# A change to a kernel

A Trainium2 kernel in raw Bass. Each change is traced through the code before it is run; then its result is given, and at the end why.

## The inputs

From the reference program:

~~~python
kernel_name = 'mk_metaformer_d1_conv_nchw384_r4_bbacc4'
~~~

The reference program's inputs, by name, type and shape:

~~~text
x: float32 [4, 96, 56, 56]
L0_conv_xl: float32 [1]
L0_conv_qkv_w: float32 [288, 96]
L0_conv_proj_w: float32 [96, 96]
L0_conv_proj_b: float32 [96]
L0_ffn_gate_w: float32 [96, 4]
L0_ffn_gate_b: float32 [4]
L0_ffn_w1: float32 [4, 96, 384]
L0_ffn_b1: float32 [4, 384]
L0_ffn_w2: float32 [4, 384, 96]
L0_ffn_b2: float32 [4, 96]
~~~

## The kernel

This version passes the check below. Parts that the changes do not touch are left out, as marked.

~~~python
from contextlib import ExitStack
import numpy as np
import concourse.bass as bass
from concourse import mybir
F32 = mybir.dt.float32
F16 = mybir.dt.float16
I32 = mybir.dt.int32
ALU = mybir.AluOpType
ACT = mybir.ActivationFunctionType
AX = mybir.AxisListType
B, C, H, W = 4, 96, 56, 56
SP = 8
G = H // SP
GP = G + 2
N = G * G
K9 = 3 * GP
PT = 2 * W
TU = SP * W // PT
UT = TU * PT
T = G * TU
IMG = H * W
TOK = B * IMG
HEADS = 8
HD = C // HEADS
HALF = 64
ZONE = 32
GROUPS = HEADS * ZONE // 128
E = 4
HID = 4 * C
CH = HID // 128
# ... lines 31 to 33 left out
NEG = -1.0e30
AW = GP * GP + GP
CE = C + E
XC = CE + 2
NP = GP * GP
XR = C + G
# ... lines 40 to 46 stand in the diff
def constants():
    p = np.arange(128)
# ... lines 49 to 51 left out
    onehot = (cell[:, None] == np.arange(G)[None]).astype(np.float64)
    zone = (p[:, None] // ZONE == np.arange(4)[None]).astype(np.float64)
    order = np.tile(np.arange(E)[None], (128, 1))
    table = np.concatenate([np.eye(128), centre, onehot, zone, order], axis=1)
# ... lines 56 to 58 left out
    cells = ((np.arange(IMG) % W) // SP)[None, :] == np.arange(G)[:, None]
    col = np.tile(np.arange(GP), 3)
    near = np.where(np.abs(col[None] - (np.arange(G) + 1)[:, None]) <= 1, 0.0, NEG)
    near = np.tile(np.concatenate([near, np.zeros((G, E))], axis=1), (1, G))
# ... lines 63 to 65 left out
def build(nc, x, xtok, table, inner, cells, near, ones, wqkv, wproj, bproj, projx, gate_w, gate_b, w1, b1, w2, b2, out):
    with ExitStack() as ctx:
        def sb(name, shape, dt=F32):
            return ctx.enter_context(nc.sbuf_tensor(name, shape, dt))
        def sem(name):
            return ctx.enter_context(nc.semaphore(name))
        tab = sb("tab", [128, table.shape[1]])
        at = [0]
# ... lines 74 to 76 left out
        ident = cut(128)
        centring = cut(C)[0:C, :]
        onehot, zone_of, order = cut(G)[0:PT, :], cut(4), cut(E)[0:PT, :]
# ... lines 80 to 85 stand in the diff
        gate_st = sb("gate_st", [C, E])
        gate_c = sb("gate_c", [C, E])
# ... lines 88 to 93 left out
        b2_hl = sb("b2_hl", [128, E * C], F16)
        b2_low = sb("b2_low", [1, E * C], F16)
        xt = sb("xt", [PT, B, T, XC])
        xch = sb("xch", [XR, IMG])
        st1 = sb("st1", [PT, T, 6])
# ... lines 99 to 105 stand in the diff
        rstd2 = sb("rstd2", [PT, T])
# ... lines 107 to 114 stand in the diff
        affs = sb("affs", [PT, 3, T])
        aff16 = sb("aff16", [PT, T, 3 * ZONE], F16)
# ... lines 117 to 120 left out
        qm = sb("qm", [128, GROUPS, 4, HALF])
        kk = sb("kk", [128, GROUPS, N])
# ... lines 123 to 128 stand in the diff
        aoT = sb("aoT", [CB, AW])
        so = sb("so", [3 * ZONE, G, CE], F16)
# ... lines 131 to 133 left out
        gl = sb("gl", [PT, 2, T, E])
        gs = sb("gs", [PT, 3, T])
# ... lines 136 to 151 stand in the diff
        stage = h32[:].rearrange("p i c n -> p (i c n)")
        w1_st = stage[0:CB, 0:E * HID]
        w2_st = stage[:, E * HID:E * HID + E * CH * C]
        ps = ctx.enter_context(nc.psum_tensor("ps", [128, 8, BANK], F32))
        names = """
            tab_in small_in gatew_in weights_in near_in cells_in xa_in0 xa_in1 xa_in2 xa_in3
            xb_in0 xb_in1 xb_in2 xb_in3
# ... lines 159 to 165 stand in the diff
        S = {n: sem(n) for n in names}
        Y, SIDE = 6, 7
# ... lines 168 to 189 stand in the diff
                return None
            part, parts = entry[3:5] or (0, 1)
            return (b + entry[0], entry[1], entry[2]), part, parts
# ... lines 193 to 201 stand in the diff
                    if read_at(b, slot, half):
                        visits.append((read_at(b, slot, half), SIDE))
        number = {v: n for n, (v, _) in enumerate(visits)}
        bank_of = {v: bank for v, bank in visits}
        def place(v):
            return ps[:, bank_of[v], :]
        def reader_of(v):
            return "side_" + READER[v[1]]
        def reads_up_to(v):
            return sum(reader_of(u) == reader_of(v) for u, _ in visits[0:number[v] + 1])
# ... lines 212 to 214 left out
        def last_before_slots(bank):
            return [u for u, where in visits[0:len(BEFORE)] if where == bank][-1]
# ... lines 217 to 224 left out
        def _(sp):
            def load_tokens(b):
                for part, t0, t1 in (("a", 0, T // 2), ("b", T // 2, T)):
# ... lines 228 to 239 stand in the diff
            sp.dma_start(aoT[C:CB, :], inner).then_inc(S["near_in"], 16)
            load_tokens(2)
            sp.wait_ge(S["side_done"], number[(0, "LOG", 3)] + 1)
            load_channels(1)
            load_tokens(3)
            sp.wait_ge(S["weights_set"], 1)
# ... lines 246 to 256 left out
        def _(pool):
# ... lines 258 to 272 left out
            def tokens_low(b, r):
                pool.wait_ge(S["xs_ready"], b * G + r + 1)
                pool.wait_ge(S["xhi_ready"], b * G + r + 1)
                rows = slice(r * TU, (r + 1) * TU)
                pool.tensor_tensor(x16[:, rows, 1, :], xs[:, rows, :], x16[:, rows, 0, :], ALU.subtract
                                   ).then_inc(S["xlo_ready"], 1)
# ... lines 279 to 281 left out
            for b in range(B):
                for slot in range(SLOTS):
# ... lines 284 to 298 stand in the diff
                act.dma_start(dst, src).then_inc(S[name], 16)
            act.wait_ge(S["zeros_set"], 1)
            act.activation(scrap[:, 1:2], scrap[:, 0:1], ACT.Exp)
            act.wait_ge(S["xch_in"], 16)
            for dst, src in ((w1_st[0:C, :], w1), (w1_st[C:CB, :], b1), (w2_st, w2), (b2_st[:], b2)):
                act.dma_start(dst, src).then_inc(S["weights_in"], 16)
            def opened(v):
                act.wait_ge(S["side_done"], number[v] + 1)
                return place(v)
            def split_weights():
                act.wait_ge(S["weights_in"], 64)
                act.activation(w1_hi[:], w1_st, ACT.Copy, scale=WS).then_inc(S["w_hi"], 1)
# ... lines 311 to 324 stand in the diff
                act.wait_ge(S["shifted"], 2 * b + k + 1)
                act.activation(aff[:, t0:t1, :], aff[:, t0:t1, :], ACT.Exp).then_inc(S["exp_ready"], 1)
            def affinities_high(b):
                act.wait_ge(S["aff_ready"], 2 * b + 2)
                if b > 0:
                    act.wait_ge(S["side_done"], number[(b - 1, "AFT", 3)] + 1)
# ... lines 331 to 338 left out
                         ).then_inc(S["side_act"], 1)
            def super_turned(b):
# ... lines 341 to 349 stand in the diff
            def heads_turned(b):
                bank = opened((b, "HET", 0))
                act.copy(aoT[0:C, 0:GP * GP].rearrange("p (i j) -> p i j", j=GP)[:, 1:G + 1, 1:G + 1],
                         bank[0:C, 0:N].rearrange("p (i j) -> p i j", j=G)).then_inc(S["side_act"], 1)
            def projected(b, k):
                rows = project_rows(k)
# ... lines 356 to 361 left out
            def tokens_high(b, r):
                act.wait_ge(S["xs_ready"], b * G + r + 1)
                if b > 0:
                    act.wait_ge(S["xlo_ready"], (b - 1) * G + r + 1)
                    act.wait_ge(S["side_done"], number[(b - 1, "TRN", r)] + 1)
                rows = slice(r * TU, (r + 1) * TU)
                act.copy(x16[:, rows, 0, :], xs[:, rows, :]).then_inc(S["xhi_ready"], 1)
            def tokens_turned(b, r):
                bank = opened((b, "TRN", r))
                if r == 0 and b >= 2:
# ... lines 372 to 384 stand in the diff
                    super_turned(b)
                elif kind == "PRT":
# ... lines 387 to 393 left out
            def hidden_high(i):
# ... lines 395 to 400 left out
                act.activation(hh[:, i % 3, :, 0:UT], z, ACT.Gelu, scale=1.0 / WS).then_inc(S["hh_ready"], 1)
            def hidden_full(i):
                z = ps[:, CH * (i % 2):CH * (i % 2) + CH, 0:UT]
                if i < 2:
                    act.wait_ge(S["weights_set"], 1)
# ... lines 406 to 431 stand in the diff
            tokens_turned(0, 1)
            hidden_high(1)
            hidden_full(1)
            for i in range(ALL):
# ... lines 436 to 440 left out
                    hidden_high(i + 2)
                    hidden_full(i + 2)
# ... lines 443 to 459 stand in the diff
            class Steps:
                def __init__(self, name):
                    self.sem, self.n = S[name], 0
                def mark(self, ins):
                    ins.then_inc(self.sem, 1)
                    self.n += 1
                def settle(self):
                    dve.wait_ge(self.sem, self.n)
                def link(self, ins):
                    self.mark(ins)
                    self.settle()
            n1, n2 = Steps("norm1_step"), Steps("norm2_step")
            at, gt, wt = Steps("attn_step"), Steps("gate_step"), Steps("weights_step")
            def opened(v):
                dve.wait_ge(S["side_done"], number[v] + 1)
# ... lines 475 to 489 stand in the diff
                s.mark(dve.scalar_tensor_tensor(out=m[:, 2, :], in0=m[:, 0, :], scalar=0.25, in1=m[:, 0, :],
                                                op0=ALU.mult, op1=ALU.mult))
                s.link(dve.tensor_scalar(m[:, 1, :], m[:, 1, :], 1.0 / C, eps, ALU.mult, ALU.add))
                return dve.tensor_tensor(m[:, 3, :], m[:, 2, :], m[:, 1, :], ALU.add)
            def statistics(b, t0, t1):
                for part, first, last in (("a", 0, T // 2), ("b", T // 2, T)):
                    if t0 < last and t1 > first:
                        dve.wait_ge(S[f"x{part}_in{b}"], 16)
# ... lines 498 to 508 stand in the diff
                n1.mark(dve.tensor_scalar(rc[:, b, :], rstd, float(C) ** -0.5 / (SP * SP), None, ALU.mult))
            def cell_weights(b):
# ... lines 511 to 523 stand in the diff
                    dve.wait_ge(S["aff_ready"], 2 * b)
                    dve.wait_ge(S["affr_ready"], 2 * b)
                z = opened((b, "LOG", k))[0:PT, 0:(t1 - t0) * NLOG].rearrange("p (t n) -> p t n", n=NLOG)
                n1.mark(dve.tensor_tensor(aff[:, t0:t1, :], z[:, :, 0:K9], per_token(rc[:, b, t0:t1], K9), ALU.mult))
                dve.tensor_copy(xt[:, b, t0:t1, C:CE], z[:, :, K9:NLOG]).then_inc(S["side_dve"], 1)
# ... lines 529 to 564 left out
            def queries(b):
# ... lines 566 to 571 left out
                dve.tensor_copy(vT[:, :, 0:HD], bank[0:N, 2 * GROUPS * N:2 * GROUPS * N + C].rearrange(
                    "n (h d) -> n h d", d=HD)).then_inc(S["side_dve"], 1)
            def shift_scores(b):
                bank = opened((b, "SCO", 0))
                z = bank[:, 0:4 * N].rearrange("p (h n) -> p h n", h=4)
# ... lines 577 to 582 stand in the diff
                at.link(dve.reciprocal(arec[:], heads[:, :, HD]))
                dve.tensor_tensor(ao[:].rearrange("n (h d) -> n h d", d=HD), heads[:, :, 0:HD],
                                  arec[:].unsqueeze(2).to_broadcast([N, HEADS, HD]), ALU.mult
                                  ).then_inc(S["side_dve"], 1)
            def projected(b, k):
                rows = project_rows(k)
# ... lines 589 to 599 left out
            def pixel_statistics(b, r):
                dve.wait_ge(S["side_dve"], reads_up_to((b, "PIX", r)))
                for t in range(r * TU, (r + 1) * TU):
                    ins = dve.bn_stats(st2[:, t, :], xt[:, b, t, 0:C])
                n2.mark(ins)
            def pixel_variance(b):
                n2.settle()
                n2.mark(dve.tensor_tensor(mom2[:, 4, :], st2[:, :, 1], st2[:, :, 4], ALU.add))
                n2.link(variance(n2, st2, mom2, 1e-5))
# ... lines 609 to 615 stand in the diff
                dve.wait_ge(S["norm_ready"], b + 1)
                if b > 0:
                    dve.wait_ge(S["xhi_ready"], (b - 1) * G + r + 1)
                    dve.wait_ge(S["xlo_ready"], (b - 1) * G + r + 1)
                for t in range(r * TU, (r + 1) * TU):
                    ins = dve.tensor_scalar(xs[:, t, :], xt[:, b, t, 0:C], rstd2[:, t:t + 1], mr[:, t:t + 1], ALU.mult,
# ... lines 622 to 625 left out
            def gate_logits(b):
# ... lines 627 to 631 left out
                gt.link(dve.tensor_tensor(g, g, gate_bb[0:PT, :].unsqueeze(1).to_broadcast([PT, T, E]), ALU.add))
                gt.link(dve.tensor_reduce(gs[:, 0, :], g, AX.X, ALU.max))
# ... lines 634 to 653 stand in the diff
                gt.link(dve.reciprocal(gs[:, 2, :], gs[:, 2, :]))
                dve.scalar_tensor_tensor(out=g, in0=g, scalar=1.0 / WS, in1=over_experts(gs[:, 2, :]), op0=ALU.mult,
                                         op1=ALU.mult).then_inc(S["gate_ready"], 1)
            def split_weights():
                dve.wait_ge(S["weights_in"], 64)
                dve.wait_ge(S["w_hi"], 3)
                for hi, lo, src in ((w1_hi[:], w1_lo[:], w1_st), (b2_hl[0:1, :], b2_low[:], b2_st[:]),
                                    (w2_hi[:].rearrange("p a c -> p (a c)"),
                                     w2_lo[:].rearrange("p a c -> p (a c)"), w2_st)):
# ... lines 663 to 673 stand in the diff
                    super_normalised(b)
# ... lines 675 to 691 left out
            def add_expert(i):
# ... lines 693 to 695 left out
                if slot == 0:
                    dve.wait_ge(S["gate_ready"], b + 1)
                if i > 0:
                    dve.wait_ge(S["sum_done"], i)
                for j in range(TU):
                    t = r * TU + j
                    ins = dve.scalar_tensor_tensor(out=xt[:, b, t, 0:C], in0=ps[0:PT, Y, j * C:(j + 1) * C],
# ... lines 703 to 722 stand in the diff
            dve.tensor_copy(gd[:, :, :, 3], order.unsqueeze(1).to_broadcast([PT, T, E]))
# ... lines 724 to 731 left out
            affinity_weights(0, 0)
# ... lines 733 to 768 stand in the diff
                if first and READER[first[1]] == "dve":
# ... lines 770 to 773 left out
                    side_read(second)
# ... lines 775 to 812 stand in the diff
            def bank(v):
                u = before_in_bank(v)
                if u is not None:
                    pe.wait_ge(S[reader_of(u)], reads_up_to(u))
# ... lines 817 to 836 stand in the diff
                    pe.wait_ge(S["side_act"], reads_up_to((b, "CEN", 0)))
                    pe.wait_ge(S["xch_in"], 16 * (b + 1))
                o = bank((b, "LOG", k))
                for t in range(t0, t1):
                    ins = pe.matmul(o[0:PT, (t - t0) * NLOG:(t - t0 + 1) * NLOG], xch[:, t * PT:(t + 1) * PT],
                                    sfw[:, t // TU, :], start=True, stop=True)
                ins.then_inc(S["side_done"], 1)
# ... lines 844 to 920 left out
            def turn_tokens(b, r):
# ... lines 922 to 924 left out
                for half in range(2):
                    for j in range(TU):
                        c0 = (half * UT + j * PT) // 2
                        ins = pe.transpose(o[0:C, c0:c0 + PT // 2].bitcast(F16), x16[:, r * TU + j, half, :],
                                           ident16[0:PT, 0:PT])
                ins.then_inc(S["side_done"], 1)
# ... lines 931 to 939 stand in the diff
                    sum_super(b, part, parts)
                elif kind == "AFT":
                    turn_affinities(b, k)
                elif kind == "SUPT":
                    turn_super_back(b)
                elif kind == "QKV":
                    queries(b)
                elif kind == "SCO":
                    scores(b)
                elif kind == "PRT":
                    turn_probabilities(b)
                elif kind == "HEA":
                    heads(b)
                elif kind == "HET":
                    turn_heads(b)
                elif kind == "PRO":
                    project(b, k)
                elif kind == "PIX":
                    pixels(b, k)
                elif kind == "TRN":
                    turn_tokens(b, k)
# ... lines 961 to 973 left out
            def second_layer(i):
# ... lines 975 to 987 left out
                for j in range(TU):
                    for c in range(CH):
                        ins = pe.matmul(y[:, j, :], hl[:, i % 2, c, j * PT:j * PT + 128], w2_hi[:, e * CH + c, :],
                                        start=False, stop=(j == TU - 1 and c == CH - 1), skip_group_check=True)
                ins.then_inc(S["y_done"], 1)
            def keep_busy(n):
# ... lines 994 to 1005 stand in the diff
                    pe.matmul(ps[0:CB, 1, 0:E], projx_sb[:], gate_c[:], start=True, stop=True
                              ).then_inc(S["gatew_done"], 1)
                    pe.wait_ge(S["gatew_set"], 2)
                    pe.wait_ge(S["cells_in"], 32)
                    pe.wait_ge(S["ident16_set"], 1)
                if v == (0, "QKV", 0):
                    pe.wait_ge(S["near_in"], 16)
# ... lines 1013 to 1039 stand in the diff
                    side(*side_at(b, slot, 0))
                if i + 2 < ALL:
# ... lines 1042 to 1051 left out
    table, inner, cells, near, ones = constants()
# ... lines 1053 to 1083 left out
~~~

## The check

Each version is built for the chip and then run in the instruction-level simulator with its race detector on. The run must end, and the outputs must be finite and agree with the reference within bounds. A version can fail by a data race, a semaphore race, a deadlock, NaN or inf, wrong values, a read of memory that it has not written, or a refusal by the build. The simulator fills memory that was never written with NaN and refuses most reads of bytes that still belong to an earlier tile.

## Change 1, to the kernel above

~~~diff
--- before.py
+++ after.py
@@ -40,7 +40,7 @@
 NLOG = K9 + E
 HALF_T = (0, 16, T)
 QUARTER_T = (0, 8, 16, 22, T)
-NORMAL = {0: 2, 4: 3, 9: 4, 12: 5, 16: 6}
+NORMAL = {0: 2, 3: 3, 8: 4, 13: 5, 17: 6}
 SLOTS = G * E
 ALL = B * SLOTS
 FW = UT + 128 - PT
@@ -80,6 +80,7 @@
         ident16 = sb("ident16", [128, 128], F16)
         ones16 = sb("ones16", [128, 128], F16)
         scrap = sb("scrap", [1, 2])
+        spare = sb("spare", [1, 1])
         wqkv_sb = sb("wqkv_sb", [C, 2 * HEADS * ZONE + C])
         wproj_sb = sb("wproj_sb", [CB, CE])
         projx_sb = sb("projx_sb", [C, CB])
@@ -99,7 +100,7 @@
         mom1 = sb("mom1", [PT, 4, T])
         rstd1 = sb("rstd1", [PT, B, T])
         rc = sb("rc", [PT, B, T])
-        cellw = sb("cellw", [PT, G * (TU * N + G)])
+        cellw = sb("cellw", [PT, T, G])
         affr = sb("affr", [PT, G * (TU * NP + GP)])
         st2 = sb("st2", [PT, T, 6])
         mom2 = sb("mom2", [PT, 5, T])
@@ -107,8 +108,7 @@
         mr = sb("mr", [PT, T])
         newt = sb("newt", [PT, 2, T])
         seed = sb("seed", [PT, T], I32)
-        sg = sb("sg", [N, C])
-        sgm = sb("sgm", [N, 1])
+        sg = sb("sg", [C, NP])
         sfw = sb("sfw", [XR, G, NLOG])
         aff = sb("aff", [PT, T, K9])
         affn = sb("affn", [PT, T, K9])
@@ -123,6 +123,7 @@
         vT = sb("vT", [N, HEADS, HD + 1])
         peak = sb("peak", [128, 4])
         prob = sb("prob", [128, 4, N])
+        pden = sb("pden", [128, 4, N])
         probT = sb("probT", [N, 4, 128])
         arec = sb("arec", [N, HEADS])
         ao = sb("ao", [N, C])
@@ -136,16 +137,13 @@
         gw = sb("gw", [PT, T, 3 * 7])
         gd = sb("gd", [PT, T, E, 4])
         ga = sb("ga", [PT, T, E])
+        ge = sb("ge", [PT, T, E])
+        gden = sb("gden", [PT, T, E])
         h32 = sb("h32", [128, 2, CH, UT])
         hh = sb("hh", [128, 3, CH, FW], F16)
         hl = sb("hl", [128, 2, CH, FW], F16)
-        def cell_weight(t):
-            return cellw[:, t * N:(t + 1) * N]
         def super_weight(t):
             return affr[:, t * NP:(t + 1) * NP]
-        def own_cells():
-            return cellw[:].rearrange("p (r q) -> p r q", r=G)[:, :, 0:TU * N].rearrange(
-                "p r (j k) -> p r j k", j=TU)[:, :, :, 0:G]
         def own_super(r0, r1):
             return affr[:].rearrange("p (r q) -> p r q", r=G)[:, r0:r1, 0:TU * NP].rearrange(
                 "p r (j k) -> p r j k", j=TU)[:, :, :, 0:K9]
@@ -159,7 +157,7 @@
             xch_in b2_moved out_stored
             ones_in zeros_set pool_set ident16_set gatew_done gatew_set w_hi weights_set
             cell_ready shifted exp_ready scale_ready aff_ready affr_ready
-            aff_hi aff_lo prob_ready so_hi so_mid norm_ready xs_ready xhi_ready xlo_ready
+            aff_hi aff_lo prob_tanh prob_ready so_hi so_mid norm_ready xs_ready xhi_ready xlo_ready
             gate_shifted gate_exp gate_ready
             side_done side_act side_dve z_done hh_ready h_ready hl_ready y_done sum_done
             norm1_step norm2_step attn_step gate_step weights_step""".split()
@@ -168,22 +166,25 @@
         IDLE = 2
         READER = {"SF": "dve", "CEN": "act", "LOG": "dve", "SFT": "dve", "AFT": "act", "SUPT": "act", "QKV": "dve",
                   "SCO": "dve", "PRT": "act", "HEA": "dve", "HET": "act", "PRO": "dve", "PIX": "dve", "TRN": "act"}
-        BEFORE = ([(0, "SF", 0), (0, "CEN", 0), (0, "LOG", 0), (0, "LOG", 1), (0, "LOG", 2), (0, "LOG", 3),
-                   (0, "SFT", 0), (0, "AFT", 0), (0, "SUPT", 0), (0, "AFT", 1), (0, "QKV", 0), (0, "AFT", 2),
-                   (0, "SCO", 0), (0, "AFT", 3), (0, "PRT", 0), (0, "HEA", 0), (0, "HET", 0), (0, "PRO", 0),
-                   (0, "PRO", 1)] + [(0, "PIX", r) for r in range(G)] + [(1, "SF", 0), (1, "CEN", 0), (0, "TRN", 0)])
-        BETWEEN = [(0, "TRN", 1)] + [(1, "LOG", k) for k in range(4)]
-        TABLE = {(1, 0): (2, "SF", 0, 0, 4), (1, 1): (2, "SF", 0, 1, 4), (2, 0): (2, "SF", 0, 2, 4),
-                 (2, 1): (2, "SF", 0, 3, 4), (3, 0): (2, "CEN", 0), (3, 1): (0, "TRN", 2),
-                 (4, 0): (1, "SFT", 0, 0, 4), (4, 1): (1, "SFT", 0, 1, 4), (5, 0): (1, "SFT", 0, 2, 4),
-                 (5, 1): (1, "SFT", 0, 3, 4), (6, 0): (1, "SUPT", 0), (6, 1): (1, "AFT", 0), (7, 0): (1, "QKV", 0),
-                 (7, 1): (1, "AFT", 1), (8, 0): (1, "SCO", 0), (8, 1): (0, "TRN", 3), (9, 0): (1, "AFT", 2),
-                 (9, 1): (1, "PRT", 0), (10, 0): (1, "HEA", 0), (10, 1): (1, "AFT", 3), (11, 0): (1, "HET", 0),
-                 (11, 1): (1, "PRO", 0), (12, 0): (1, "PRO", 1), (12, 1): (0, "TRN", 4), (13, 0): (1, "PIX", 0),
-                 (14, 0): (1, "PIX", 1), (15, 0): (1, "PIX", 2), (15, 1): (0, "TRN", 5), (16, 0): (1, "PIX", 3),
-                 (17, 0): (1, "PIX", 4), (18, 0): (1, "PIX", 5), (18, 1): (2, "LOG", 0), (19, 0): (1, "PIX", 6),
-                 (19, 1): (2, "LOG", 1), (20, 0): (2, "LOG", 2), (20, 1): (0, "TRN", 6), (21, 0): (2, "LOG", 3),
-                 (24, 0): (1, "TRN", 0), (26, 0): (1, "TRN", 1)}
+        BEFORE = ([(0, "SF", k) for k in range(4)] + [(0, "CEN", 0)] + [(0, "LOG", k) for k in range(4)]
+                  + [(0, "SFT", 0), (0, "AFT", 0), (0, "SUPT", 0), (0, "AFT", 1), (0, "QKV", 0), (0, "AFT", 2),
+                     (0, "SCO", 0), (0, "AFT", 3), (0, "PRT", 0), (0, "HEA", 0), (0, "HET", 0), (0, "PRO", 0),
+                     (0, "PRO", 1)]
+                  + [(0, "PIX", 0), (1, "SF", 0), (0, "PIX", 1), (1, "SF", 1), (0, "PIX", 2), (1, "SF", 2),
+                     (0, "PIX", 3), (1, "SF", 3), (0, "PIX", 4), (0, "PIX", 5), (0, "PIX", 6), (1, "CEN", 0)]
+                  + [(1, "LOG", k) for k in range(4)] + [(0, "TRN", 0)])
+        BETWEEN = [(0, "TRN", 1)]
+        TABLE = {(2, 0): (0, "TRN", 2), (5, 0): (0, "TRN", 3),
+                 (6, 0): (1, "SFT", 0, 0, 4), (6, 1): (1, "SFT", 0, 1, 4), (7, 0): (1, "SFT", 0, 2, 4),
+                 (7, 1): (1, "SFT", 0, 3, 4), (8, 0): (1, "SUPT", 0), (8, 1): (1, "QKV", 0), (9, 0): (1, "SCO", 0),
+                 (9, 1): (1, "AFT", 0), (10, 0): (1, "AFT", 1), (10, 1): (0, "TRN", 4), (11, 0): (1, "PRT", 0),
+                 (11, 1): (1, "HEA", 0), (12, 0): (1, "HET", 0), (12, 1): (1, "PRO", 0), (13, 0): (1, "PRO", 1),
+                 (13, 1): (1, "AFT", 2), (14, 0): (1, "AFT", 3),
+                 (15, 0): (1, "PIX", 0), (15, 1): (2, "SF", 0), (16, 0): (1, "PIX", 1), (16, 1): (2, "SF", 1),
+                 (17, 0): (1, "PIX", 2), (17, 1): (0, "TRN", 5), (18, 0): (1, "PIX", 3), (18, 1): (2, "SF", 2),
+                 (19, 0): (1, "PIX", 4), (19, 1): (2, "SF", 3), (20, 0): (1, "PIX", 5), (20, 1): (2, "CEN", 0),
+                 (21, 0): (1, "PIX", 6), (21, 1): (0, "TRN", 6), (22, 0): (2, "LOG", 0), (22, 1): (2, "LOG", 1),
+                 (23, 0): (2, "LOG", 2), (23, 1): (2, "LOG", 3), (25, 0): (1, "TRN", 0), (27, 0): (1, "TRN", 1)}
         def side_at(b, slot, half):
             entry = TABLE.get((slot, half))
             if entry is None or b + entry[0] >= B:
@@ -193,9 +194,9 @@
         def read_at(b, slot, half):
             entry = side_at(b, slot, half)
             return entry[0] if entry and entry[1] == entry[2] - 1 else None
-        ROTATE = (SIDE, 5, 4)
-        visits = [(v, Y if v[1] in ("SF", "SFT") else ROTATE[n % 3]) for n, v in enumerate(BEFORE)]
-        visits += [(v, (SIDE, Y)[n % 2]) for n, v in enumerate(BETWEEN)]
+        ROTATE = (SIDE, Y, 5, 4, 3)
+        visits = [(v, ROTATE[n % 5]) for n, v in enumerate(BEFORE)]
+        visits += [(v, SIDE) for v in BETWEEN]
         for b in range(B):
             for slot in range(SLOTS):
                 for half in range(2):
@@ -228,12 +229,7 @@
                     sp.dma_start(xt[:, b, t0:t1, :], xtok[:, b, t0:t1, :]).then_inc(S[f"x{part}_in{b}"], 16)
             def load_channels(b):
                 sp.dma_start(xch[0:C, :], x[:, b * IMG:(b + 1) * IMG]).then_inc(S["xch_in"], 16)
-            for dst, src, name in (
-                    (tab[:], table, "tab_in"), (gate_st[:], gate_w, "gatew_in"), (projx_sb[:], projx, "gatew_in")):
-                sp.dma_start(dst, src).then_inc(S[name], 16)
             load_tokens(0)
-            for dst, src in ((sfw[C:XR, :, :].rearrange("p r n -> p (r n)"), near), (xch[C:XR, :], cells)):
-                sp.dma_start(dst, src).then_inc(S["cells_in"], 16)
             load_channels(0)
             load_tokens(1)
             sp.wait_ge(S["pool_set"], 2)
@@ -284,15 +280,17 @@
                     if slot in NORMAL:
                         tokens_low(b, NORMAL[slot])
                     if b + 1 < B:
-                        if slot == 2:
+                        if slot == 4:
                             affinities_scaled(b + 1)
-                        if slot == 3:
+                        if slot == 6:
                             affinities_low(b + 1)
-                        if slot in (22, 23):
-                            tokens_low(b + 1, slot - 22)
+                        if slot in (23, 24):
+                            tokens_low(b + 1, slot - 23)
         @block.scalar
         def _(act):
             for dst, src, name in (
+                    (tab[:], table, "tab_in"), (gate_st[:], gate_w, "gatew_in"), (projx_sb[:], projx, "gatew_in"),
+                    (sfw[C:XR, :, :].rearrange("p r n -> p (r n)"), near, "cells_in"), (xch[C:XR, :], cells, "cells_in"),
                     (wproj_sb[0:C, 0:C], wproj, "small_in"), (wproj_sb[C:CB, 0:C], bproj, "small_in"),
                     (wqkv_sb[:], wqkv, "small_in"), (gate_bb[:], gate_b.to_broadcast([128, E]), "small_in"),
                     (xhl[C:CB, :, :, :].rearrange("p i h n -> p (i h n)"), ones, "ones_in")):
@@ -311,14 +309,11 @@
                 act.activation(w2_hi[:].rearrange("p a c -> p (a c)"), w2_st, ACT.Copy, scale=WS
                                ).then_inc(S["w_hi"], 1)
                 act.activation(b2_hl[0:1, :], b2_st[:], ACT.Copy, scale=WS).then_inc(S["w_hi"], 1)
-            def cells_turned(b):
+            def cells_centred(b):
                 bank = opened((b, "CEN", 0))
-                if b == 0:
-                    act.wait_ge(S["zeros_set"], 5)
                 for i in range(3):
-                    r0, r1 = max(0, 1 - i), min(G, G + 1 - i)
-                    ins = act.copy(sfw[0:C, r0:r1, i * GP + 1:i * GP + 1 + G],
-                                   bank[0:C, (r0 + i - 1) * G:(r1 + i - 1) * G].rearrange("p (r j) -> p r j", j=G))
+                    ins = act.copy(sfw[0:C, :, i * GP:(i + 1) * GP],
+                                   bank[0:C, i * GP:(i + G) * GP].rearrange("p (r j) -> p r j", j=GP))
                 ins.then_inc(S["side_act"], 1)
             def affinity_exponentials(b, k):
                 t0, t1 = half_tiles(k)
@@ -341,9 +336,9 @@
                 bank = opened((b, "SUPT", 0))
                 act.copy(sfn[:].rearrange("p (i j) -> p i j", j=G), bank[0:C, 0:NP].rearrange("p (i j) -> p i j", j=GP)[
                     :, 1:G + 1, 1:G + 1]).then_inc(S["side_act"], 1)
-            def attention_exponentials(b):
+            def attention_tanh(b):
                 act.wait_ge(S["side_dve"], reads_up_to((b, "SCO", 0)))
-                act.activation(prob[:], prob[:], ACT.Exp, scale=float(HD) ** -0.5).then_inc(S["prob_ready"], 1)
+                act.activation(prob[:], prob[:], ACT.Tanh, scale=0.5 * float(HD) ** -0.5).then_inc(S["prob_tanh"], 1)
             def probabilities_turned(b):
                 bank = opened((b, "PRT", 0))
                 act.copy(probT[:].rearrange("n h m -> n (h m)"), bank[0:N, :]).then_inc(S["side_act"], 1)
@@ -372,13 +367,15 @@
                     act.wait_ge(S["z_done"], (b - 1) * SLOTS)
                 act.copy(xhl[0:C, b % 2, :, r * UT:(r + 1) * UT],
                          bank[0:C, 0:UT].bitcast(F16).rearrange("p (h n) -> p h n", h=2)).then_inc(S["side_act"], 1)
-            def gate_exponentials(b):
+            def gate_tanh(b):
                 act.wait_ge(S["gate_shifted"], b + 1)
-                act.activation(gl[:, b % 2, :, :], gl[:, b % 2, :, :], ACT.Exp).then_inc(S["gate_exp"], 1)
+                if b > 0:
+                    act.wait_ge(S["gate_ready"], b)
+                act.activation(ge[:], gl[:, b % 2, :, :], ACT.Tanh, scale=0.5).then_inc(S["gate_exp"], 1)
             def side_read(v):
                 b, kind, k = v
                 if kind == "CEN":
-                    cells_turned(b)
+                    cells_centred(b)
                 elif kind == "AFT":
                     affinities_turned(b, k)
                 elif kind == "SUPT":
@@ -406,26 +403,26 @@
                 else:
                     act.wait_ge(S["hl_ready"], i - 1)
                 act.activation(h32[:, i % 2, :, :], z, ACT.Gelu, scale=1.0 / WS).then_inc(S["h_ready"], 1)
-            cells_turned(0)
+            cells_centred(0)
+            split_weights()
             affinity_exponentials(0, 0)
             affinity_exponentials(0, 1)
+            act.activation(scrap[:, 1:2], scrap[:, 0:1], ACT.Gelu)
             affinities_high(0)
-            split_weights()
             affinities_turned(0, 0)
             super_turned(0)
             affinities_turned(0, 1)
             affinities_turned(0, 2)
+            attention_tanh(0)
             affinities_turned(0, 3)
-            attention_exponentials(0)
             probabilities_turned(0)
             heads_turned(0)
             projected(0, 0)
             projected(0, 1)
-            cells_turned(1)
             tokens_high(0, 0)
-            gate_exponentials(0)
-            act.activation(scrap[:, 1:2], scrap[:, 0:1], ACT.Gelu)
+            cells_centred(1)
             tokens_turned(0, 0)
+            gate_tanh(0)
             tokens_high(0, 1)
             hidden_high(0)
             hidden_full(0)
@@ -443,17 +440,17 @@
                 if slot in NORMAL:
                     tokens_high(b, NORMAL[slot])
                 if b + 1 < B:
-                    if slot == 1:
+                    if slot == 2:
                         affinity_exponentials(b + 1, 0)
                         affinity_exponentials(b + 1, 1)
-                    if slot == 3:
+                    if slot == 5:
                         affinities_high(b + 1)
-                    if slot == 8:
-                        attention_exponentials(b + 1)
-                    if slot == 22:
+                    if slot == 9:
+                        attention_tanh(b + 1)
+                    if slot == 23:
                         tokens_high(b + 1, 0)
-                    if slot == 23:
-                        gate_exponentials(b + 1)
+                        gate_tanh(b + 1)
+                    if slot == 24:
                         tokens_high(b + 1, 1)
         @block.vector
         def _(dve):
@@ -475,15 +472,15 @@
                 return place(v)
             def per_token(v, n):
                 return v.unsqueeze(2).to_broadcast([PT, v.shape[1], n])
-            def newton(s, y, v):
+            def newton_begin(s, y, v):
                 s.link(dve.tensor_scalar(seed[:], v.bitcast(I32), 1, None, ALU.logical_shift_right))
                 s.link(dve.tensor_scalar(y.bitcast(I32), seed[:], -1, 0x5f3759df, ALU.mult, ALU.add))
-                for _ in range(3):
-                    s.link(dve.tensor_tensor(newt[:, 0, :], y, y, ALU.mult))
-                    s.link(dve.scalar_tensor_tensor(out=newt[:, 1, :], in0=newt[:, 0, :], scalar=-0.5, in1=v,
-                                                    op0=ALU.mult, op1=ALU.mult))
-                    s.link(dve.scalar_tensor_tensor(out=y, in0=newt[:, 1, :], scalar=1.5, in1=y, op0=ALU.add,
-                                                    op1=ALU.mult))
+            def newton_step(s, y, v):
+                s.link(dve.tensor_tensor(newt[:, 0, :], y, y, ALU.mult))
+                s.link(dve.scalar_tensor_tensor(out=newt[:, 1, :], in0=newt[:, 0, :], scalar=-0.5, in1=v, op0=ALU.mult,
+                                                op1=ALU.mult))
+                s.link(dve.scalar_tensor_tensor(out=y, in0=newt[:, 1, :], scalar=1.5, in1=y, op0=ALU.add,
+                                                op1=ALU.mult))
             def variance(s, st, m, eps):
                 s.mark(dve.tensor_tensor(m[:, 0, :], st[:, :, 1], st[:, :, 4], ALU.subtract))
                 s.link(dve.tensor_tensor(m[:, 1, :], st[:, :, 2], st[:, :, 5], ALU.add))
@@ -498,11 +495,15 @@
                 for t in range(t0, t1):
                     ins = dve.bn_stats(st1[:, t, :], xt[:, b, t, 0:C])
                 n1.mark(ins)
-            def deviation(b):
-                rstd = rstd1[:, b, :]
+            def deviation_begin(b):
                 n1.settle()
                 n1.link(variance(n1, st1, mom1, 1e-6))
-                newton(n1, rstd, mom1[:, 3, :])
+                newton_begin(n1, rstd1[:, b, :], mom1[:, 3, :])
+                newton_step(n1, rstd1[:, b, :], mom1[:, 3, :])
+            def deviation_end(b):
+                rstd = rstd1[:, b, :]
+                newton_step(n1, rstd, mom1[:, 3, :])
+                newton_step(n1, rstd, mom1[:, 3, :])
                 n1.mark(dve.tensor_tensor(xt[:, b, :, CE], mom1[:, 3, :], rstd, ALU.mult))
                 n1.mark(dve.scalar_tensor_tensor(out=xt[:, b, :, CE + 1], in0=st1[:, :, 1], scalar=-1.0,
                                                  in1=st1[:, :, 4], op0=ALU.mult, op1=ALU.subtract))
@@ -511,13 +512,14 @@
                 n1.settle()
                 if b == 0:
                     dve.wait_ge(S["tab_in"], 16)
-                dve.tensor_tensor(own_cells(), rstd1[:, b, :].rearrange("p (r j) -> p r j", r=G).unsqueeze(3).to_broadcast(
-                    [PT, G, TU, G]), onehot.unsqueeze(1).unsqueeze(1).to_broadcast([PT, G, TU, G]), ALU.mult
-                                  ).then_inc(S["cell_ready"], 1)
-            def cells_summed(b):
-                bank = opened((b, "SF", 0))
-                at.link(dve.tensor_scalar(sgm[:], bank[0:N, CE + 1:CE + 2], 0.5, None, ALU.mult))
-                dve.tensor_scalar(sg[:], bank[0:N, 0:C], sgm[:], None, ALU.add).then_inc(S["side_dve"], 1)
+                dve.tensor_tensor(cellw[:], per_token(rstd1[:, b, :], G), onehot.unsqueeze(1).to_broadcast([PT, T, G]),
+                                  ALU.mult).then_inc(S["cell_ready"], 1)
+            def cells_summed(b, k):
+                bank = opened((b, "SF", k))
+                rows = slice(1 + 2 * k, 1 + min(G, 2 * k + 2))
+                dve.tensor_copy(sg[:].rearrange("p (i j) -> p i j", j=GP)[:, rows, 1:G + 1],
+                                bank[0:C, 0:G * (rows.stop - rows.start)].rearrange("p (i j) -> p i j", j=G)
+                                ).then_inc(S["side_dve"], 1)
             def logits(b, k):
                 t0, t1 = QUARTER_T[k], QUARTER_T[k + 1]
                 if b > 0 and k == 0:
@@ -577,6 +579,12 @@
                 at.link(dve.tensor_reduce(peak[:], z, AX.X, ALU.max))
                 dve.tensor_tensor(prob[:], z, peak[:].unsqueeze(2).to_broadcast([128, 4, N]), ALU.subtract
                                   ).then_inc(S["side_dve"], 1)
+            def attention_weights(b):
+                dve.wait_ge(S["prob_tanh"], b + 1)
+                at.link(dve.tensor_scalar(pden[:], prob[:], -1.0, 1.0, ALU.mult, ALU.add))
+                at.link(dve.reciprocal(pden[:], pden[:]))
+                dve.scalar_tensor_tensor(out=prob[:], in0=prob[:], scalar=1.0, in1=pden[:], op0=ALU.add, op1=ALU.mult
+                                         ).then_inc(S["prob_ready"], 1)
             def finish_heads(b):
                 bank = opened((b, "HEA", 0))
                 heads = bank[0:N, 0:HEADS * (HD + 1)].rearrange("n (h d) -> n h d", d=HD + 1)
@@ -609,7 +617,9 @@
             def pixel_deviation(b):
                 if b > 0:
                     dve.wait_ge(S["xs_ready"], b * G)
-                newton(n2, rstd2[:], mom2[:, 3, :])
+                newton_begin(n2, rstd2[:], mom2[:, 3, :])
+                for _ in range(3):
+                    newton_step(n2, rstd2[:], mom2[:, 3, :])
                 dve.scalar_tensor_tensor(out=mr[:], in0=mom2[:, 4, :], scalar=-0.5, in1=rstd2[:], op0=ALU.mult,
                                          op1=ALU.mult).then_inc(S["norm_ready"], 1)
             def normalise(b, r):
@@ -634,20 +644,28 @@
                 dve.tensor_tensor(g, g, over_experts(gs[:, 0, :]), ALU.subtract).then_inc(S["gate_shifted"], 1)
             def gate_ranks(b):
                 g = gl[:, b % 2, :, :]
-                dve.wait_ge(S["gate_exp"], b + 1)
+                dve.wait_ge(S["gate_shifted"], b + 1)
                 for d in range(1, E):
                     ins = dve.tensor_tensor(gw[:, :, (d - 1) * 7 + 3:(d - 1) * 7 + 3 + E - d], g[:, :, d:E],
                                             g[:, :, 0:E - d], ALU.is_gt)
-                gt.mark(ins)
-                gt.link(dve.tensor_reduce(gs[:, 1, :], g, AX.X, ALU.add))
+                gt.link(ins)
                 gt.link(dve.tensor_tensor(
-                    gd[:, :, :, 0:3], gw[:].rearrange("p t (d l) -> p t d l", l=7)[:, :, :, 3:7].rearrange("p t d e -> p t e d"),
+                    gd[:, :, :, 0:3],
+                    gw[:].rearrange("p t (d l) -> p t d l", l=7)[:, :, :, 3:7].rearrange("p t d e -> p t e d"),
                     gw[:, :, 2:20].rearrange("p t (d l) -> p t d l", l=6)[:, :, :, 0:E].rearrange("p t d e -> p t e d"),
                     ALU.subtract))
-                gt.link(dve.tensor_reduce(ga[:], gd[:], AX.X, ALU.add))
+                gt.mark(dve.tensor_reduce(ga[:], gd[:], AX.X, ALU.add))
+            def gate_exponentials(b):
+                dve.wait_ge(S["gate_exp"], b + 1)
+                gt.link(dve.tensor_scalar(gden[:], ge[:], -1.0, 1.0, ALU.mult, ALU.add))
+                gt.link(dve.reciprocal(gden[:], gden[:]))
+                gt.link(dve.scalar_tensor_tensor(out=ge[:], in0=ge[:], scalar=1.0, in1=gden[:], op0=ALU.add,
+                                                 op1=ALU.mult))
+                gt.mark(dve.tensor_reduce(gs[:, 1, :], ge[:], AX.X, ALU.add))
             def gate_weights(b):
                 g = gl[:, b % 2, :, :]
-                gt.link(dve.scalar_tensor_tensor(out=g, in0=ga[:], scalar=1.5, in1=g, op0=ALU.is_lt, op1=ALU.mult))
+                gt.settle()
+                gt.link(dve.scalar_tensor_tensor(out=g, in0=ga[:], scalar=1.5, in1=ge[:], op0=ALU.is_lt, op1=ALU.mult))
                 gt.link(dve.tensor_reduce(gs[:, 2, :], g, AX.X, ALU.add))
                 gt.link(dve.scalar_tensor_tensor(out=gs[:, 2, :], in0=gs[:, 1, :], scalar=1e-9, in1=gs[:, 2, :],
                                                  op0=ALU.mult, op1=ALU.add))
@@ -663,11 +681,11 @@
                     wt.mark(dve.scalar_tensor_tensor(out=lo, in0=src, scalar=WS, in1=hi, op0=ALU.mult,
                                                      op1=ALU.subtract))
                 wt.settle()
-                dve.memset(scrap[:, 0:1], 0.0).then_inc(S["weights_set"], 1)
+                dve.memset(spare[:], 0.0).then_inc(S["weights_set"], 1)
             def side_read(v):
                 b, kind, k = v
                 if kind == "SF":
-                    cells_summed(b)
+                    cells_summed(b, k)
                 elif kind == "LOG":
                     logits(b, k)
                 elif kind == "SFT":
@@ -703,20 +721,22 @@
                                                    scalar=gl[:, b % 2, t, e:e + 1], in1=xt[:, b, t, 0:C], op0=ALU.mult,
                                                    op1=ALU.add)
                 ins.then_inc(S["sum_done"], 1)
-            for n, what in enumerate((scrap[:], cellw[:], b2_hl[:], affr[:], sfw[0:C, :, :])):
+            for n, what in enumerate((scrap[:], sg[:], b2_hl[:], affr[:])):
                 dve.memset(what, 0.0).then_inc(S["zeros_set"], 1)
-            dve.wait_ge(S["zeros_set"], 5)
+            dve.wait_ge(S["zeros_set"], 4)
             statistics(0, 0, T // 2)
             statistics(0, T // 2, T)
-            deviation(0)
+            deviation_begin(0)
+            deviation_end(0)
             cell_weights(0)
+            for k in range(4):
+                cells_summed(0, k)
             dve.tensor_copy(ident16[:], ident).then_inc(S["ident16_set"], 1)
             dve.wait_ge(S["gatew_done"], 1)
             dve.tensor_copy(gate_c[:], ps[0:C, 0, 0:E]).then_inc(S["gatew_set"], 1)
             dve.wait_ge(S["gatew_set"], 1)
             dve.tensor_copy(sfw[0:C, :, K9:NLOG], gate_c[:].unsqueeze(1).to_broadcast([C, G, E])
                             ).then_inc(S["gatew_set"], 1)
-            cells_summed(0)
             dve.wait_ge(S["gatew_done"], 2)
             dve.wait_ge(S["small_in"], 64)
             dve.tensor_copy(wproj_sb[:, C:CE], ps[0:CB, 1, 0:E]).then_inc(S["gatew_set"], 1)
@@ -733,36 +753,37 @@
             affinity_sums(0, 1)
             affinities_scaled_first(1)
             affinity_weights(0, 1)
-            statistics(1, 0, 7)
+            split_weights()
             super_normalised(0)
-            split_weights()
+            statistics(1, 0, 16)
             dve.wait_ge(S["pool_set"], 4)
             queries(0)
-            statistics(1, 7, 11)
+            statistics(1, 16, 21)
             shift_scores(0)
-            statistics(1, 11, 21)
+            attention_weights(0)
+            statistics(1, 21, T)
+            deviation_begin(1)
             finish_heads(0)
-            statistics(1, 21, T)
+            deviation_end(1)
             projected(0, 0)
             projected(0, 1)
-            deviation(1)
             cell_weights(1)
             for r in range(G):
                 add_pixels(0, r)
+                if r < 4:
+                    cells_summed(1, r)
                 pixel_statistics(0, r)
             pixel_variance(0)
             pixel_deviation(0)
             normalise(0, 0)
             gate_logits(0)
             normalise(0, 1)
-            cells_summed(1)
+            for k in range(4):
+                logits(1, k)
             gate_ranks(0)
+            gate_exponentials(0)
             gate_weights(0)
             low_part(0)
-            for k in range(4):
-                logits(1, k)
-            statistics(2, 0, T)
-            deviation(2)
             for i in range(ALL):
                 b, slot = divmod(i, SLOTS)
                 first, second = read_at(b, slot, 0), read_at(b, slot, 1)
@@ -775,38 +796,44 @@
                 if slot in NORMAL:
                     normalise(b, NORMAL[slot])
                 if b + 1 < B:
-                    if slot == 0:
+                    if slot == 1:
                         affinity_shift(0)
-                    if slot == 1:
+                    if slot == 2:
                         affinity_shift(1)
-                    if slot == 2:
+                    if slot == 4:
                         affinity_sums(b + 1, 0)
                         affinity_sums(b + 1, 1)
-                    if slot == 3:
+                    if slot == 5:
                         affinity_weights(b + 1, 0)
                         affinity_weights(b + 1, 1)
-                    if 13 <= slot <= 19:
-                        pixel_statistics(b + 1, slot - 13)
-                    if slot == 20:
+                    if slot == 10:
+                        attention_weights(b + 1)
+                    if 15 <= slot <= 21:
+                        pixel_statistics(b + 1, slot - 15)
+                    if slot == 22:
                         pixel_variance(b + 1)
                         pixel_deviation(b + 1)
-                    if slot == 21:
+                    if slot == 23:
                         normalise(b + 1, 0)
-                    if slot == 22:
                         gate_logits(b + 1)
-                    if slot == 23:
+                    if slot == 24:
                         normalise(b + 1, 1)
                     if slot == 25:
+                        gate_exponentials(b + 1)
+                    if slot == 26:
                         gate_ranks(b + 1)
-                    if slot == 26:
+                    if slot == 27:
                         gate_weights(b + 1)
                 if b + 2 < B:
-                    if slot == 0:
+                    if slot in (6, 7):
+                        statistics(b + 2, 8 * (slot - 6), 8 * (slot - 5))
+                    if slot in (9, 11):
+                        statistics(b + 2, 16 + 3 * (slot - 9), 16 + 3 * (slot - 7))
+                    if slot == 12:
+                        deviation_begin(b + 2)
+                    if slot == 14:
+                        deviation_end(b + 2)
                         cell_weights(b + 2)
-                if b == 0 and 5 <= slot <= 11:
-                    statistics(3, 4 * (slot - 5), 4 * (slot - 4))
-                if b == 0 and slot == 12:
-                    deviation(3)
                 add_expert(i)
         @block.tensor
         def _(pe):
@@ -817,20 +844,21 @@
                 return place(v)
             def share(n, part, parts):
                 return range(n * part // parts, n * (part + 1) // parts)
-            def sum_cells(b, part, parts):
-                v = (b, "SF", 0)
-                if part == 0:
+            def sum_cells(b, k):
+                if k == 0:
                     pe.wait_ge(S["cell_ready"], b + 1)
-                    bank(v)
-                for t in share(T, part, parts):
-                    ins = pe.matmul(place(v)[0:N, 0:XC], cell_weight(t), xt[:, b, t, :], start=(t == 0), stop=(t == T - 1),
-                                    skip_group_check=True)
-                if part == parts - 1:
-                    ins.then_inc(S["side_done"], 1)
-            def turn_cells(b):
-                pe.wait_ge(S["side_dve"], reads_up_to((b, "SF", 0)))
+                o = bank((b, "SF", k))
+                for r in range(2 * k, min(G, 2 * k + 2)):
+                    c0 = (r - 2 * k) * G
+                    for j in range(TU):
+                        t = r * TU + j
+                        ins = pe.matmul(o[0:C, c0:c0 + G], xt[:, b, t, 0:C], cellw[:, t, :], start=(j == 0),
+                                        stop=(j == TU - 1))
+                ins.then_inc(S["side_done"], 1)
+            def centre_cells(b):
+                pe.wait_ge(S["side_dve"], reads_up_to((b, "SF", 3)))
                 o = bank((b, "CEN", 0))
-                pe.transpose(o[0:C, 0:N], sg[:], ident[0:N, 0:N]).then_inc(S["side_done"], 1)
+                pe.matmul(o[0:C, 0:NP], centring, sg[:], start=True, stop=True).then_inc(S["side_done"], 1)
             def logits(b, k):
                 t0, t1 = QUARTER_T[k], QUARTER_T[k + 1]
                 if k == 0:
@@ -931,9 +959,9 @@
             def side(v, part=0, parts=1):
                 b, kind, k = v
                 if kind == "SF":
-                    sum_cells(b, part, parts)
+                    sum_cells(b, k)
                 elif kind == "CEN":
-                    turn_cells(b)
+                    centre_cells(b)
                 elif kind == "LOG":
                     logits(b, k)
                 elif kind == "SFT":
@@ -994,12 +1022,12 @@
                 for _ in range(n):
                     pe.matmul(ps[:, IDLE, 0:TU * C], ones16[:], ones16[:, 0:C].unsqueeze(1).to_broadcast([128, TU, C]),
                               start=True, stop=True)
+            pe.wait_ge(S["pool_set"], 1)
+            keep_busy(62)
             pe.wait_ge(S["tab_in"], 16)
             pe.wait_ge(S["gatew_in"], 32)
             pe.matmul(ps[0:C, 0, 0:E], centring, gate_st[:], start=True, stop=True).then_inc(S["gatew_done"], 1)
-            pe.wait_ge(S["zeros_set"], 5)
-            pe.wait_ge(S["pool_set"], 1)
-            keep_busy(44)
+            pe.wait_ge(S["zeros_set"], 4)
             for v in BEFORE:
                 if v == (0, "LOG", 0):
                     pe.wait_ge(S["gatew_set"], 1)
@@ -1013,27 +1041,19 @@
                     pe.wait_ge(S["small_in"], 64)
                     pe.wait_ge(S["gatew_set"], 3)
                     pe.wait_ge(S["pool_set"], 7)
-                if v[1] == "PIX":
-                    side(v)
-                    side((1, "SF", 0), v[2], G)
-                elif v == (1, "CEN", 0):
-                    keep_busy(24)
-                    side(v)
-                elif v != (1, "SF", 0):
-                    side(v)
+                side(v)
                 if v[1] in ("SUPT", "QKV", "SCO", "PRT", "HEA", "HET"):
                     keep_busy(3)
             pe.wait_ge(S["weights_set"], 1)
             pe.wait_ge(S["b2_moved"], 16)
             pe.wait_ge(S["ones_in"], 16)
             first_layer(0)
-            for where in (4, 5):
+            for where in (3, 4, 5):
                 pe.wait_ge(S[reader_of(last_before_slots(where))], reads_up_to(last_before_slots(where)))
             first_layer(1)
             for v in BETWEEN:
                 side(v)
-            for v in [u for u in BETWEEN if bank_of[u] == Y]:
-                pe.wait_ge(S[reader_of(v)], reads_up_to(v))
+            pe.wait_ge(S[reader_of(last_before_slots(Y))], reads_up_to(last_before_slots(Y)))
             for i in range(ALL):
                 b, slot = divmod(i, SLOTS)
                 if side_at(b, slot, 0):
~~~

### Trace

1. The diff, hunk by hunk.
 - `NORMAL` slots move.
 - `spare`, `pden`, `ge`, `gden` are new; `cellw` becomes [PT,T,G]; `sg` becomes [C,NP]; `sgm` and two helpers go.
 - Semaphore `prob_tanh` is added.
 - `BEFORE`, `BETWEEN`, `TABLE` and `ROTATE` (banks 7,6,5,4,3) are rewritten.
 - SP's tab, gate, near and cells loads move to the ACT queue. Pool slots shift.
 - ACT: `cells_centred`, tanh in place of two exps, `split_weights` earlier, slots shifted.
 - DVE: newton split, `cells_summed(b, k)`, `attention_weights`, gate split, `zeros_set` 5 to 4, `sfw` memset dropped, slots shifted.
 - PE: `sum_cells(b, k)`, `centre_cells`, warm-up order and waits.

2. Constants: G=7, GP=9, NP=81, K9=27, T=28, TU=4, SLOTS=28, CH=3. `cellw` shrinks from 7*(196+7)=1421 floats to 196. `pden` adds 196, `ge` and `gden` 112 each, `spare` one; `sg` goes from 96 to 81. SBUF use falls.

3. Cell sums. For k=0, r=0,1 write columns 0:7 and 7:14; for k=3 only r=6 writes 0:7. Does the second group's `start=True` harm the first? The Trainium skill's PSUM page says the bits are cleared and the data kept, and group r=0 is finished by then. `cells_summed` uses rows 1:3 for k=0 and 7:8 for k=3, widths 14 and 7, which match. The border of `sg` is zero from its memset, followed by `dve.wait_ge(S["zeros_set"], 4)`.

4. Is the mean still removed? Formerly the CE+1 column (minus twice the mean) was added at 0.5. Now `pe.matmul(o[0:C, 0:NP], centring, sg[:]...)` applies the matrix that already centres `gate_st`. Zero border columns stay zero. The definition of `centre` is left out, but its name and use agree.

5. `sfw` lost its memset: is each byte written? `cells_centred` copies columns i*9:(i+1)*9 for i=0..2, all 7 rows, from bank columns i*9:(i+7)*9; i=2 gives 18:81, inside 81. Columns 27:31 come from the `gate_c` broadcast, and rows C:XR from the `near` DMA. Covered. PE waits `gatew_set` 2 and `cells_in` 32 before LOG(0,0), and `side_act` for CEN.

6. The removed ACT wait on `zeros_set` 5 also protected `b2_hl`, memset by DVE and then written by ACT's `split_weights`. `cells_centred(0)` comes first and opens on `side_done` 5, which PE raises only after `pe.wait_ge(S["zeros_set"], 4)`. The order is transitive. Omitted lines were not altered, and none printed waits for 5.

7. `sg` and `cellw` are single buffers. `cell_weights(1)` follows `cells_summed(0, 3)`, which waited for SF's matmuls. `cell_weights(2)` at slot 14 follows SF(1,3)'s read, and `cell_weights(3)` follows SF(2,3) at slot 19 of b=0. `sg` for b=1 is rewritten after DVE passed LOG(0,·), later on PE than CEN(0). SF(2,0) at slot 15 follows `logits(1, 3)`, also past CEN(1). PE's read of `xt` is ordered through `cell_ready`, raised after DVE waited for the token DMAs. Both are closed by the `side_done` counts.

8. Reader order. `reads_up_to` needs each reader to follow the visits.
 - DVE warm-up: SF0..3, LOG0..3, SFT, QKV, SCO, HEA, PRO0, PRO1, then PIX0, SF(1,0), ... PIX3, SF(1,3), PIX4..6, LOG(1,0..3). `if r < 4: cells_summed(1, r)` after `add_pixels` fits.
 - ACT: CEN0, AFT0, SUPT, AFT1, AFT2, AFT3, PRT, HET, CEN1, TRN(0,0), TRN(0,1). This fits, with `attention_tanh(0)` between AFT2 and AFT3, waiting only for SCO's read.

9. Banks. `BEFORE` holds 9+13+12+4+1=39 visits. The last five, n=34..38, use banks 3,7,6,5,4. `first_layer(1)` writes 3,4,5 and now waits for all three; Y=6 waits on `last_before_slots(Y)`; bank 7 goes through `bank(v)`. Are banks 0..2 free for `first_layer(0)`? The gate reads there are behind `gatew_set` 3, and `keep_busy` is PE's own. No collision.

10. Could the warm-up lock? ACT `tokens_high(0, 0)` precedes `cells_centred(1)` and needs `normalise(0, 0)`, which on DVE comes after the PIX and SF(1, 0..3) reads. PE reaches CEN(1) after SF(1,3). DVE's `logits(1, k)` comes after `normalise(0, 1)` and before gate work; `gate_tanh(0)` waits `gate_shifted` from `gate_logits(0)`, earlier still. DVE `split_weights` waits `w_hi` 3; ACT raises it before its exponentials. LOG(1) needs `xch_in` 32, loaded after LOG(0,3). No cycle.

11. Slots. Shift 1,2; ACT exp 2; sums 4; pool scale 4; weights 5; high part 5; low part 6; SFT 6,7; SUPT (8,0); QKV (8,1). QKV needs ACT's same-slot half-0 read, which the old HET/PRO pair at slot 11 also required, so that dependence direction is met by the unchanged loop. SCO (9,0), tanh 9, weights 10, PRT (11,0), HEA (11,1), HET (12,0): each producer precedes. AFT2 and AFT3 end at 14, PIX0 is at 15. TRN5 at 17 precedes `first_layer` of slot 20, issued at 18; TRN6 at 21 precedes slot 24's, issued at 22. TRN(b+1,0) at 25 precedes issue at 26.

12. Statistics for b+2: 0:8, 8:16, 16:22, 22:28; complete. `deviation_begin` at 12 and `deviation_end` at 14 share `newt` and `seed` with `pixel_deviation` at 22, so there is no overlap, and `link` settles each step. In warm-up `deviation_end(1)` ends before `pixel_deviation(0)`. `normalise(b, 6)` at slot 17 precedes `rstd2`'s rewrite at 22.

13. Tanh form: exp(x)=(1+tanh(x/2))/(1-tanh(x/2)), x ≤ 0 after the maximum is taken off, so the denominator lies in 1..2 and is never zero. Cancellation near -1 costs only absolute error around 1e-7. `prob` uses scale 0.5*HD^-0.5, correct.

14. Gate buffers. `gate_ranks` reads `g` while ACT reads it too: read against read. `gate_weights` writes `g` after `gate_exponentials` waited `gate_exp`, both in warm-up and at 25/26/27. ACT rewrites `ge` only after `act.wait_ge(S["gate_ready"], b)`, which follows DVE's linked reads. Ranking shifted logits instead of their exponentials keeps the order. `gt.settle()` covers the marked `ga` and `gs`.

15. `spare` replaces `scrap` in DVE's memset, so ACT's Gelu preload reads `scrap` without a racing writer. ACT's moved DMAs keep counts 16, 32 and 32.

16. Weighing: no step leaves a fault. The riskiest new access is PE's use of banks 3 to 5 straight after the longer `BEFORE`, closed by `for where in (3, 4, 5)`; next is `b2_hl`, closed through PE's `zeros_set` wait. Residual doubt rests on left-out lines. The forecast is a pass.

Verdict before the run: it passes the check (chance of passing: 85 in 100).

### Result

The version passed the check. It also gave the right result on a Trainium2 chip.

## Why change 1 passed

A near version failed with a data race:

~~~text
RaceCondition: Single-core race (core 0)
WRITE(scrap) without proper synchronization with prior op READ(scrap) which is Activation instruction #24, but this WRITE is only synchronized with Activation instructions through #23.
Prior Instruction I-278 : ACT Activation out=[dt.float32@scrap_set+1:[[2, 1], [1, 1]]] in=[dt.float32@scrap_set:[[2, 1], [1, 1]], 0, 1, 0] func=ActivationFunctionType.Gelu 
Current Instruction I-1277 : DVE Memset wait:S[weights_step]>=3 out=[dt.float32@scrap_set:[[2, 1], [1, 1]]] mode=Const constant=0  update:S[weights_set]++1
~~~

From that version to this one:

~~~diff
--- before.py
+++ after.py
@@ -81,4 +81,5 @@
         ones16 = sb("ones16", [128, 128], F16)
         scrap = sb("scrap", [1, 2])
+        spare = sb("spare", [1, 1])
         wqkv_sb = sb("wqkv_sb", [C, 2 * HEADS * ZONE + C])
         wproj_sb = sb("wproj_sb", [CB, CE])
@@ -681,5 +682,5 @@
                                                      op1=ALU.subtract))
                 wt.settle()
-                dve.memset(scrap[:, 0:1], 0.0).then_inc(S["weights_set"], 1)
+                dve.memset(spare[:], 0.0).then_inc(S["weights_set"], 1)
             def side_read(v):
                 b, kind, k = v
~~~

The tightest place is the two-element `scrap`. The change moves the activation `act.activation(scrap[:, 1:2], scrap[:, 0:1], ACT.Gelu)` forward, to just after `affinity_exponentials(0, 1)`. The change keeps it safe with `dve.memset(spare[:], 0.0).then_inc(S["weights_set"], 1)`: nothing in the Vector `split_weights` writes `scrap` any more, and its first element keeps the zero from the start-up memset.

The near version differs only in that line and the `spare` allocation. Its message names the pair: the Gelu read, Activation #24, and the Vector memset, ordered only through #23. The Vector queue had waited on `w_hi` 3, and #23 is likely the last affinity exponential, whose result it also uses. Both precede the Gelu in Activation order, so no wait covers #24.

In the earlier kernel the same memset wrote `scrap`, but the Gelu came after `gate_exponentials(0)`, which waits `gate_shifted`. Vector raises that after the memset, so the read was ordered behind the write. The earlier Exp read of `scrap` precedes `w_hi`.

The rule comes from the message: a write needs a semaphore path from every earlier read by another engine. The near race stores zero over zero, so a wrong chip result is unlikely; not run.

The trace in hindsight. The forecast was right. Step 15 decided it: it sees that `spare` leaves the Gelu read "without a racing writer", which is exactly the near version's fault, though it does not trace the order the old code relied on. Recounts hold: 39 visits, the last five on banks 3, 7, 6, 5, 4; `cellw` 1421 to 196 floats; CEN(0) opening at `side_done` 5. Step 16 called banks 3 to 5 riskiest; the near run put the fault in `scrap` instead. Step 4 rested on the left-out definition of `centre`, and step 6 on left-out waits; the pass settles both, and the chip gave the right result.

To carry over. When a dummy activation is moved earlier, check every other engine's later write to its scratch operand: waits that covered the activations before it do not cover the moved read.
